# A change to a kernel

A Trainium2 kernel in raw Bass. Each change is traced through the code before it is run; then its result is given, and at the end why.

## The inputs

From the reference program:

~~~python
kernel_name = 'mk_recurrent_d2_jaxref_r8_03f8a8'
~~~

The reference program's inputs, by name, type and shape:

~~~text
L0_attn_x: float32 [8, 512, 128]
L0_attn_Wz: float32 [128, 128]
L0_attn_bz: float32 [128]
L0_attn_Wx: float32 [128, 128]
L0_attn_bx: float32 [128]
L0_attn_WB: float32 [128, 16]
L0_attn_bB: float32 [16]
L0_attn_WC: float32 [128, 16]
L0_attn_bC: float32 [16]
L0_attn_Wdt: float32 [128, 128]
L0_attn_bdt: float32 [128]
L0_attn_A_log: float32 [128, 16]
L0_attn_Wout: float32 [128, 128]
L0_attn_bout: float32 [128]
L0_ffn_router_w: float32 [8, 128]
L0_ffn_w1_w: float32 [8, 512, 128]
L0_ffn_w1_b: float32 [8, 512]
L0_ffn_w2_w: float32 [8, 128, 512]
L0_ffn_w2_b: float32 [8, 128]
L0_ffn_wg_w: float32 [8, 512, 128]
L0_ffn_wg_b: float32 [8, 512]
L1_attn_WQ: float32 [128, 128]
L1_attn_WK: float32 [128, 128]
L1_attn_WV: float32 [128, 128]
L1_ffn_w_ln1: float32 [128]
L1_ffn_Wq: float32 [128, 1024]
L1_ffn_Wkva: float32 [128, 48]
L1_ffn_Wkvb: float32 [16, 512]
L1_ffn_Wo: float32 [1024, 128]
L1_ffn_w_ln2: float32 [128]
L1_ffn_Wgate: float32 [128, 8]
L1_ffn_expert_bias: float32 [8]
L1_ffn_Wg: float32 [8, 128, 64]
L1_ffn_Wu: float32 [8, 128, 64]
L1_ffn_Wd: float32 [8, 64, 128]
L1_ffn_sWg: float32 [1, 128, 64]
L1_ffn_sWu: float32 [1, 128, 64]
L1_ffn_sWd: float32 [1, 64, 128]
~~~

## The kernel

This version passes the check below. Parts that the changes do not touch are left out, as marked.

~~~python
from contextlib import ExitStack
import numpy as np
import concourse.bass as bass
from concourse import mybir
ALU = mybir.AluOpType
ACT = mybir.ActivationFunctionType
AX = mybir.AxisListType.X
F32 = mybir.dt.float32
BF16 = mybir.dt.bfloat16
F32R = mybir.dt.float32r
U32 = mybir.dt.uint32
P = 128
B, L = 8, 512
J = L // P
NS = 16
E, FF = 8, 512
FT = FF // P
H, HP = 16, 8
ROPE, LAT = 32, 16
KD = ROPE + LAT + 1
I1 = 64
MT = E * I1 // P
EPS = 1e-5
MASKED = -1e30
T = B * J
ROWS = 2 * P
NW = (2 * B * L + E * (ROWS - 1)) // ROWS
NT = 2 * NW
XW = 3 * FF
XB = 2 * FF + P
XS = 2 * FF + 2 * FT
FETCHED = 8
WEIGHTS = [
# ... lines 34 to 38 left out
    ("before", [P, P]), ("ones", [P, P]), ("steps", [P, T]), ("tiles", [P, NT]),
# ... lines 40 to 44 left out
DRAM_ONLY = {"wexp", "bexp"}
SETUP_ONLY = {"mask", "mask_t", "wq", "wk", "wq_nope_t", "wkvb_t", "wo_nope", "a_log", "bz"}
LAYER0_ONLY = {"before", "ones", "steps", "tiles", "router0"}
DRAM_ONLY = {"wexp", "bexp", "cos", "sin", "sel_bc", "sel_comb", "sel_den", "wq_swap", "wk_swap"}
LATE = {"wq1", "wk1", "wv1", "wg1", "wu1", "wd1", "ln1", "ln2", "one_row", "wlat", "router1", "bias1"}
BROADCAST = {"bout", "bias1"}
FIRST = ("ident", "router0")
COUNTS = ("before", "ones", "steps", "tiles")
SCAN_PARTS = ("wdt", "wbc", "bdt", "bbc", "wx", "wz", "bx", "bz", "a_log", "wout", "bout")
OTHERS = ("wq_nope_t", "wkvb_t", "wo_nope", "mask", "mask_t", "wq", "wk", "lower")
KQ = KD - 1
PER = 2
NC = NS // PER
def two_layers(nc, x, w, out, xs, ys):
    with ExitStack() as ctx:
        def sb(name, shape, dt=F32):
            return ctx.enter_context(nc.sbuf_tensor(name, shape, dt))
        def sems(names, scope=ctx):
            return [scope.enter_context(nc.semaphore(n)) for n in names.split()]
        def sems_of_stage(names, scope, taken):
            first = stage_sems.num + 1 + len(taken)
            found = [scope.enter_context(nc.semaphore(n, num=first + i)) for i, n in enumerate(names.split())]
            taken += found
            return found
        c = {name: sb("c_" + name, shape) for name, shape in WEIGHTS
             if name not in SETUP_ONLY | LAYER0_ONLY | DRAM_ONLY}
        bank = [ctx.enter_context(nc.psum_tensor(f"bank{i}", [P, 2, L], F32)) for i in range(4)]
        def bk(i):
            return bank[i // 2][:, i % 2, :]
        ident16 = sb("ident16", [P, P], BF16)
        mask16 = sb("mask16", [P, P], BF16)
        mask_t16 = sb("mask_t16", [P, P], BF16)
# ... lines 77 to 86 left out
        scan = scan_tiles(nc, ctx)
        gate2 = sb("gate2", [P, 2, T])
        slot2 = sb("slot2", [P, 2, T], U32)
        bias_cols = nc.dram_tensor("bias_cols", (E, P, 2 * FT), F32, kind="Internal").ap()
        xnt_d = nc.dram_tensor("xn_turned", (B, P, L), F32, kind="Internal").ap()
        bc_d = nc.dram_tensor("scan_bc", (B, 2 * NS, L), F32, kind="Internal").ap()
        rec_d = nc.dram_tensor("head_recips", (B * 4, 32, 64), F32, kind="Internal").ap()
        gate_d = nc.dram_tensor("gates_turned", (B, E, L), F32, kind="Internal").ap()
        only0 = ctx.enter_context(ExitStack())
        expert_of = only0.enter_context(nc.sbuf_tensor("expert_of", [P, NW], U32))
        token_of = only0.enter_context(nc.sbuf_tensor("token_of", [P, NT], U32))
        bias16 = only0.enter_context(nc.sbuf_tensor("bias16", [P, E * P], BF16))
        bcol = only0.enter_context(nc.sbuf_tensor("bcol", [P, E * XB // P], F32))
        w2 = only0.enter_context(nc.sbuf_tensor("w2", [P, E * FF], F32))
        ones16 = only0.enter_context(nc.sbuf_tensor("ones16", [P, P], BF16))
        xn_t_all = only0.enter_context(nc.sbuf_tensor("xn_t_all", [P, B * L], F32))
        for name, shape in WEIGHTS:
            if name in LAYER0_ONLY:
                c[name] = only0.enter_context(nc.sbuf_tensor("c_" + name, shape, F32))
# ... lines 106 to 116 left out
def chain_of(eng, sem):
    count = [0]
    def link(ins):
        count[0] += 1
        ins.then_inc(sem, 1)
        eng.wait_ge(sem, count[0])
    return link
def span(taken):
    return range(taken[0].num, taken[0].num + len(taken))
def flat(t):
    return t.rearrange("p a b -> p (a b)")
SCAN_SEMS = ("sc_dtp sc_bcp sc_zp sc_xp sc_dtr sc_bc sc_bc_out sc_exp sc_parts sc_z sc_dt sc_u sc_a sc_ub sc_scan sc_hc sc_add sc_sum sc_yz "
             "sc_outp sc_rows sc_x")
def scan_tiles(nc, ctx):
    def sb(name, shape, dt=F32):
        return ctx.enter_context(nc.sbuf_tensor("sc_" + name, shape, dt))
    return dict(
        xn_t=sb("xn_t", [P, L]), relu_dt=sb("relu_dt", [P, L]), log_dt=sb("log_dt", [P, L]), dt=sb("dt", [P, L]),
        bc32=sb("bc32", [2 * NS, L]), z=sb("z", [P, L]), u=sb("u", [P, L]), a=sb("a", [P, 2, PER, L]),
        bc_wide=sb("bc_wide", [P, 2, 2, PER, L]),
        ub=sb("ub", [P, PER, L]), state=sb("state", [P, PER, L]), y=sb("y", [P, PER, L]), rows=sb("rows", [P, 3, J, P]))
def merged(t):
    return t.rearrange("p a b -> p (a b)")
class Scan:
    def __init__(self, nc, v, c, s, rows_in, bc_d, neg_a, half_bz):
        self.nc, self.v, self.c, self.s, self.rows_in = nc, v, c, s, rows_in
        self.bc_d, self.neg_a, self.half_bz = bc_d, neg_a, half_bz
    def project(self, what, to, xn_t):
        s, c = self.s, self.c
        weight, rows, sem = {"dt": (c["wdt"][:], P, "sc_dtp"), "bc": (c["wbc"][:, 0:2 * NS], 2 * NS, "sc_bcp"),
                             "x": (c["wx"][:], P, "sc_xp"), "z": (c["wz"][:], P, "sc_zp")}[what]
        self.nc.tensor.matmul(to[0:rows, :], weight, xn_t, start=True, stop=True).then_inc(s[sem], 1)
    def project_out(self, pe, b, to):
        pe.wait_ge(self.s["sc_yz"], b + 1)
        for j in range(J):
            last = self.nc.tensor.matmul(to[:, j * P:(j + 1) * P], self.v["z"][:, j * P:(j + 1) * P], self.c["wout"][:],
                                         start=True, stop=True)
        last.then_inc(self.s["sc_outp"], 1)
    def store_bc(self, sp, b):
        sp.wait_ge(self.s["sc_bc"], b + 1)
        sp.dma_start(self.bc_d[b], self.v["bc32"][:, :]).then_inc(self.s["sc_bc_out"], 16)
    def load_rows(self, eng, b, k, what):
        n = b * NC + k
        if k == 0:
            eng.wait_ge(self.s["sc_bc_out"], 16 * (b + 1))
        if n >= 2:
            eng.wait_ge(self.s["sc_ub" if what == 0 else "sc_hc"], n - 1)
        first = NS * what + PER * k
        eng.dma_start(self.v["bc_wide"][:, n % 2, what, :, :],
                      self.bc_d[b, first:first + PER, :].partition_broadcast(P)).then_inc(self.rows_in[what][n % 2], 16)
    def take_bc(self, act, b, at):
        act.wait_ge(self.s["sc_bcp"], b + 1)
        if b >= 1:
            act.wait_ge(self.s["sc_bc_out"], 16 * b)
        self.nc.scalar.activation(self.v["bc32"][:], at[0:2 * NS, :], ACT.Identity,
                                  bias=self.c["bbc"][0:2 * NS, :]).then_inc(self.s["sc_bc"], 1)
    def take_dt(self, act, b, at):
        af, v, s, c = self.nc.scalar.activation, self.v, self.s, self.c
        act.wait_ge(s["sc_dtp"], b + 1)
        if b >= 1:
            act.wait_ge(s["sc_dt"], b)
        af(v["log_dt"][:], at, ACT.Abs, bias=c["bdt"][:])
        af(v["relu_dt"][:], at, ACT.Relu, bias=c["bdt"][:]).then_inc(s["sc_dtr"], 1)
        act.wait_ge(s["sc_dtr"], b + 1)
        af(v["log_dt"][:], v["log_dt"][:], ACT.Exp, scale=-1.0).then_inc(s["sc_exp"], 1)
    def logarithm(self, act, b):
        act.wait_ge(self.s["sc_exp"], b + 1)
        self.nc.scalar.activation(self.v["log_dt"][:], self.v["log_dt"][:], ACT.Ln, bias=1.0).then_inc(self.s["sc_parts"], 1)
    def take_z(self, act, b, at):
        act.wait_ge(self.s["sc_zp"], b + 1)
        if b >= 1:
            act.wait_ge(self.s["sc_outp"], b)
        self.nc.scalar.activation(self.v["z"][:], at, ACT.Tanh, bias=self.half_bz[:], scale=0.5).then_inc(self.s["sc_z"], 1)
    def decay(self, act, b, k):
        n = b * NC + k
        if k == 0:
            act.wait_ge(self.s["sc_dt"], b + 1)
        if n >= 2:
            act.wait_ge(self.s["sc_scan"], n - 1)
        for j in range(PER):
            state = PER * k + j
            last = self.nc.scalar.activation(self.v["a"][:, n % 2, j, 1:L], self.v["dt"][:, 1:L], ACT.Exp,
                                             scale=self.neg_a[:, state:state + 1])
        last.then_inc(self.s["sc_a"], 1)
    def make_dt(self, dve, b):
        s, v = self.s, self.v
        dve.wait_ge(s["sc_parts"], b + 1)
        if b >= 1:
            dve.wait_ge(s["sc_a"], NC * b)
        self.nc.vector.tensor_tensor(v["dt"][:], v["relu_dt"][:], v["log_dt"][:], ALU.add).then_inc(s["sc_dt"], 1)
    def make_u(self, dve, b, at):
        s, v = self.s, self.v
        dve.wait_ge(s["sc_xp"], b + 1)
        dve.wait_ge(s["sc_dt"], b + 1)
        self.nc.vector.scalar_tensor_tensor(v["u"][:], at, self.c["bx"][:], v["dt"][:], ALU.add, ALU.mult).then_inc(s["sc_u"], 1)
    def take_x(self, act, b, at):
        act.wait_ge(self.s["sc_xp"], b + 1)
        if b >= 2:
            act.wait_ge(self.s["sc_u"], b)
        self.nc.scalar.activation(self.v["xn_t"][:], at, ACT.Identity, bias=self.c["bx"][:]).then_inc(self.s["sc_x"], 1)
    def multiply_u(self, dve, b):
        s, v = self.s, self.v
        dve.wait_ge(s["sc_x"], b)
        dve.wait_ge(s["sc_dt"], b + 1)
        self.nc.vector.tensor_tensor(v["u"][:], v["xn_t"][:], v["dt"][:], ALU.mult).then_inc(s["sc_u"], 1)
    def enter(self, dve, b, k):
        n, s, v = b * NC + k, self.s, self.v
        if k == 0:
            dve.wait_ge(s["sc_u"], b + 1)
            if b >= 1:
                dve.wait_ge(s["sc_add"], (NC - 1) * b)
        if k == 1:
            dve.wait_ge(s["sc_scan"], n)
        dve.wait_ge(self.rows_in[0][n % 2], 16 * (n // 2 + 1))
        if k >= 2:
            dve.wait_ge(s["sc_add"], (NC - 1) * b + k - 1)
        self.nc.vector.tensor_tensor(v["ub"][:], v["u"][:].unsqueeze(1).to_broadcast([P, PER, L]), v["bc_wide"][:, n % 2, 0, :, :],
                                     ALU.mult).then_inc(s["sc_ub"], 1)
    def step(self, dve, b, k):
        n, s, v = b * NC + k, self.s, self.v
        dve.wait_ge(s["sc_ub"], n + 1)
        dve.wait_ge(s["sc_a"], n + 1)
        self.nc.vector.tensor_tensor_scan(merged(v["state"][:]), merged(v["a"][:, n % 2, :, :]), merged(v["ub"][:]), 0.0,
                                          ALU.mult, ALU.add).then_inc(s["sc_scan"], 1)
    def weigh(self, dve, b, k):
        n, s, v = b * NC + k, self.s, self.v
        dve.wait_ge(s["sc_scan"], n + 1)
        if k == 0 and b >= 1:
            dve.wait_ge(s["sc_yz"], b)
        dve.wait_ge(self.rows_in[1][n % 2], 16 * (n // 2 + 1))
        to = v["ub"] if k >= 1 else v["y"]
        self.nc.vector.tensor_tensor(to[:], v["state"][:], v["bc_wide"][:, n % 2, 1, :, :], ALU.mult).then_inc(s["sc_hc"], 1)
    def add(self, dve, b, k):
        s, v = self.s, self.v
        dve.wait_ge(s["sc_hc"], b * NC + k + 1)
        if k >= 2:
            dve.wait_ge(s["sc_add"], (NC - 1) * b + k - 1)
        self.nc.vector.tensor_tensor(v["y"][:], v["y"][:], v["ub"][:], ALU.add).then_inc(s["sc_add"], 1)
    def gate(self, dve, b):
        s, v = self.s, self.v
        dve.wait_ge(s["sc_add"], (NC - 1) * (b + 1))
        self.nc.vector.tensor_tensor(v["y"][:, 1, :], v["y"][:, 0, :], v["y"][:, 1, :], ALU.add).then_inc(s["sc_sum"], 1)
        dve.wait_ge(s["sc_sum"], b + 1)
        dve.wait_ge(s["sc_z"], b + 1)
        self.nc.vector.scalar_tensor_tensor(v["z"][:], v["z"][:], 1.0, v["y"][:, 1, :], ALU.add, ALU.mult).then_inc(s["sc_yz"], 1)
    def finish(self, dve, b, at):
        dve.wait_ge(self.s["sc_outp"], b + 1)
        self.nc.vector.scalar_tensor_tensor(self.v["rows"][:, b % 3, :, :], at.rearrange("p (j d) -> p j d", j=J), 0.5,
                                            self.c["bout"][:].unsqueeze(1).to_broadcast([P, J, P]),
                                            ALU.mult, ALU.add).then_inc(self.s["sc_rows"], 1)
def route(nc, sems_of_stage, bk, c, x, xs, t):
    xn_t_all, eps = t["xn_t_all"], t["eps"]
    wq_kind, wk_kind, wvo, vaug, neg_a, w = (t[k] for k in "wq_kind wk_kind wvo vaug neg_a w".split())
    PARTS = 4
    taken = []
    with ExitStack() as own:
        def sb(name, shape, dt=F32):
            return own.enter_context(nc.sbuf_tensor(name, shape, dt))
# ... lines 275 to 289 left out
        slot = sb("slot", [P, T, E])
        n_tiles = sb("n_tiles", [P, E])
        first = sb("first", [P, E])
# ... lines 293 to 310 left out
        scan = t["scan_of"]
        x_v = x.rearrange("b (j p) d -> b p j d", p=P)
        with nc.Block() as block:
            @block.sync
            def _(sp):
                def load(name, sem):
                    src = w[name].partition_broadcast(P) if name in BROADCAST else w[name]
                    sp.dma_start(c[name][:, :], src).then_inc(sem, 16)
# ... lines 319 to 357 left out
                for table, name, first_half, second_half in tables:
                    for low in (0, 64):
                        sp.dma_start(table[low:low + 16, :], w[name][first_half, :]).then_inc(t["late_in"], 16)
                        sp.dma_start(table[low + 16:low + 32, :], w[name][second_half, :]).then_inc(t["late_in"], 16)
                        sp.dma_start(table[low + 32:low + 64, :], w[name][32:64, :]).then_inc(t["late_in"], 16)
                        late += 3
                for low in (0, 64):
                    for table, name, half in ((t["cos_q"], "cos", even), (t["sin_q"], "sin", odd)):
                        rows = w[name][half, :].unsqueeze(1).to_broadcast([16, 4, L])
                        sp.dma_start(table[low:low + 64, :], rows).then_inc(t["late_in"], 16)
                        late += 1
                sp.wait_ge(s["rows_out"], 16 * B)
# ... lines 370 to 494 left out
                g_.tensor_copy(t["ident16"][:], c["ident"][:])
                g_.tensor_copy(t["mask16"][:], c["mask"][:])
                g_.tensor_copy(t["mask_t16"][:], c["mask_t"][:])
# ... lines 498 to 533 left out
                link(v.tensor_scalar(order[:], c["tiles"][:, 0:E], -1.0, float(E), ALU.mult, ALU.add))
                dve.wait_ge(s["logits_ready"], 1)
                def of_row(col):
                    return small[:, :, col:col + 1].to_broadcast([P, T, E])
# ... lines 538 to 587 left out
                    v.tensor_tensor(at_tile[:, lo:hi, :, :], c["tiles"][:].unsqueeze(1).unsqueeze(1).to_broadcast(shape),
                                    tile_f[:, :, lo:hi].rearrange("p k i -> p i k").unsqueeze(3).to_broadcast(shape),
                                    ALU.is_equal).then_inc(s["tile_ready"], 1)
# ... lines 591 to 596 left out
                    link(v.tensor_tensor(reached[:, 0:n, :], c["tiles"][:, h:h + n].unsqueeze(2).to_broadcast([P, n, E]),
                                         first[:].unsqueeze(1).to_broadcast([P, n, E]), ALU.is_ge))
# ... lines 599 to 608 left out
SCAN_TILE, TILES_A_CHUNK = -1, 3
def experts0(nc, sems_of_stage, bk, c, xs, ys, t):
    w2, bias16, ones16, expert_of, wexp, bias_cols = t["w2"], t["bias16"], t["ones16"], t["expert_of"], t["w"]["wexp"], t["bias_cols"]
    xn_t_all, scan = t["xn_t_all"], t["scan_of"]
    taken = []
    with ExitStack() as own:
        def sb(name, shape, dt=F32):
            return own.enter_context(nc.sbuf_tensor(name, shape, dt))
        WB = 4
# ... lines 618 to 625 left out
        def inner(m):
            return ((0, 1), (2, 3), (6, 7))[m % 3]
# ... lines 628 to 631 left out
        def chunk_due(m):
            n, rest = divmod(m - SCAN_TILE, TILES_A_CHUNK)
            return (n // NC, n % NC) if rest == 0 and 0 <= n < SCANNED * NC else None
        def scan_due(m):
            at = chunk_due(m)
            return at[0] if at is not None and at[1] == 0 else None
        def turned(m):
            return min((m + 1) // 2 + 1, NW)
        with nc.Block() as block:
            @block.sync
            def _(sp):
                def stage(w):
                    if w >= WB:
                        sp.wait_ge(s["hid_ready"], 2 * (w - WB + 1))
                    e = sp.value_load(expert_of[0:1, w:w + 1], min_val=0, max_val=E - 1)
                    sp.dma_start(wst[:, w % WB, 0:2 * FF], wexp[:, bass.ds(e * XW, 2 * FF)]).then_inc(w_in[w % WB], 16)
                    sp.dma_start(wst[:, w % WB, 2 * FF:], bias_cols[bass.ds(e, 1)].rearrange("o p c -> (o p) c")).then_inc(w_in[w % WB], 16)
                def put(lo, hi):
                    sp.wait_ge(s["yrow_ready"], hi)
                    rows = ys[lo * ROWS:hi * ROWS]
                    sp.dma_start(rows.rearrange("(m p) d -> p m d", p=P), yrow[:, 2 * lo:2 * hi, :]).then_inc(s["y_out"], 16)
# ... lines 653 to 667 left out
                def turn_rows(w):
                    for m in (2 * w, 2 * w + 1):
                        pe.wait_ge(tokens_in[m % FETCHED], 16 * (m // FETCHED + 1))
                    if w >= 1:
                        pe.wait_ge(s["xcol_ready"], w)
                    for i in range(2):
                        last = nc.tensor.transpose(bk(4)[:, i * P:(i + 1) * P], xrow[:, 2 * w + i, :], c["ident"][:])
                    last.then_inc(s["xcol_psum"], 1)
# ... lines 676 to 739 left out
                def take_rows(w):
                    act.wait_ge(s["xcol_psum"], w + 1)
                    if w >= 3:
                        act.wait_ge(s["up_psum"], 2 * (w - 2))
                    af(xcol[:, w % 3, :], bk(4)[:, 0:ROWS], ACT.Copy).then_inc(s["xcol_ready"], 1)
                def take_outputs(w):
                    act.wait_ge(s["down_psum"], 2 * (w + 1))
                    af(flat(yrow[:, 2 * w:2 * w + 2, :]), bk(5)[:, 0:ROWS], ACT.Copy).then_inc(s["yrow_ready"], 1)
                def gelu(m):
                    act.wait_ge(s["gate_psum"], m + 1)
                    if m >= 3:
                        act.wait_ge(s["hid_ready"], m - 2)
                    w, part_of = divmod(m, 2)
                    for i in range(2):
                        f = 2 * FF + 2 * part_of + i
                        last = af(gel[:, m % 3, i, :], bk(inner(m)[0])[:, i * ROWS:(i + 1) * ROWS], ACT.Gelu,
                                  bias=wst[:, w % WB, f:f + 1])
                    last.then_inc(s["gel_ready"], 1)
                def take_beside(m):
                    if (b := scan_due(m + 12)) is not None and b >= 1:
                        scan.take_dt(act, b, beside)
                    if (b := scan_due(m + 10)) is not None and b >= 1:
                        scan.take_bc(act, b, beside)
                        scan.logarithm(act, b)
                    if (b := scan_due(m + 4)) is not None and b >= 1:
                        scan.take_x(act, b, beside)
                    if (b := scan_due(m - 6)) is not None and b >= 1:
                        scan.take_z(act, b, beside)
                def late(m):
                    at = chunk_due(m)
                    return m >= 2 and at is not None and at[1] % 2 == 0
# ... lines 771 to 791 left out
            @block.gpsimd
            def _(pool):
                for m in range(NT):
                    if m >= FETCHED:
                        pool.wait_ge(s["xcol_psum"], (m - FETCHED) // 2 + 1)
                    nc.gpsimd.indirect_dma_start(
                        out=xrow[:, m, :], out_offset=None, in_=xs[0:B * L],
# ... lines 799 to 809 left out
            def _(dve):
                v = nc.vector
                for m in range(SCAN_TILE, NT + 2):
# ... lines 813 to 817 left out
                        w, part_of = divmod(m, 2)
                        for i in range(2):
                            f = 2 * FF + FT + 2 * part_of + i
                            last = v.scalar_tensor_tensor(hid[:, m % 4, i, :], bk(inner(m)[1])[:, i * ROWS:(i + 1) * ROWS],
                                                          wst[:, w % WB, f:f + 1], gel[:, m % 3, i, :], ALU.add, ALU.mult)
                        last.then_inc(s["hid_ready"], 1)
                    if (b := scan_due(m - 4)) is not None and b >= 1:
                        scan.finish(dve, b - 1, beside)
                    if (at := chunk_due(m - 3)) is not None and at[1] >= 1:
                        scan.add(dve, *at)
                        if at[1] == NC - 1:
                            scan.gate(dve, at[0])
                    if (at := chunk_due(m)) is not None:
                        scan.enter(dve, *at)
                    if (at := chunk_due(m - 1)) is not None:
                        scan.step(dve, *at)
                    if (at := chunk_due(m - 2)) is not None:
                        scan.weigh(dve, *at)
                    if (b := scan_due(m + 4)) is not None and b >= 1:
# ... lines 837 to 843 left out
    def over(col):
        return small[:, :, col:col + 1].to_broadcast([P, n, E])
# ... lines 846 to 866 left out
SLOTS = 24
WHEN = dict(
# ... lines 869 to 873 left out
SCANNED, SCAN_START, SCAN_STRIDE = 3, -14, 4
SCAN_PIECES = {
# ... lines 876 to 882 left out
LEAD = 8
LAST_SLOT = SLOTS * B - 1
RING = 3
HEADS_KEPT = 4
ROWS_KEPT = 2
DENS, INVERT, SPREAD, TAKE = 7, 8, 8, 10
def layer1(nc, sems_of_stage, bk, bank, c, x, ys, out, t):
    vaug, wvo, scan, cos_k, sin_k, cos_q, sin_q = (t[k] for k in "vaug wvo scan_of cos_k sin_k cos_q sin_q".split())
# ... lines 891 to 893 left out
    with ExitStack() as own:
        def sb(name, shape, dt=F32):
            return own.enter_context(nc.sbuf_tensor(name, shape, dt))
# ... lines 897 to 931 left out
        def rows_of(tile):
            return tile[:].rearrange("p (j d) -> p j d", j=J)
# ... lines 934 to 945 left out
        key_groups = (((0, 0),), ((1, 0), (3, 3 * P)), ((2, 0),))
        KG = len(key_groups)
        query_groups = (((3, 0),), ((2, 0), (0, 3 * P)), ((1, 0),))
        def due(slot, what):
            b, rest = divmod(slot - WHEN[what], SLOTS)
            return b if rest == 0 and 0 <= b < B else None
        def late(slot, what):
            b = due(slot - 3, what)
            return b if b == B - 2 else b if (b := due(slot, what)) != B - 2 else None
        def query_rows(eng, b, tile, kind):
            m = 2 * b + tile
            if kind < 2:
                eng.wait_ge(s["rope_ready"], 2 * m + kind + 1)
            else:
                eng.wait_ge(s["lat_ready"], m + 1)
            if m >= 3 and kind == 0:
                eng.wait_ge(s["st_psum"], 12 * (m - 2))
            for par in range(2):
                low = 64 * par + 16 * kind
                eng.dma_start(q_all[low:low + 16, m % 3, :, :].bitcast(F32),
                             q_kind[64 * par:64 * par + 64, kind, :]).then_inc(q_in[tile], 16)
        def scan_start(b):
            return SCAN_START + SCAN_STRIDE * NC * (b - SCANNED)
        def scan_due(slot, what):
            for b in range(SCANNED, B):
                after, bank_of = SCAN_PIECES[scan_start(b) % SLOTS][what]
                if slot == scan_start(b) + after:
                    return b, bank_of
        def chunk_due(slot, after):
            n, rest = divmod(slot - after - SCAN_START, SCAN_STRIDE)
            return (SCANNED + n // NC, n % NC) if rest == 0 and 0 <= n < (B - SCANNED) * NC else None
        def quad_due(slot, after):
            quad, rest = divmod(slot - after, 6)
            return quad if rest == 0 and 0 <= quad < 4 * B else None
        QUADS, SLOT0, SLOT1 = 4 * B, -SLOTS - 6, SLOTS * B + SLOTS + 1
        with nc.Block() as block:
            @block.sync
            def _(sp):
                def fetch_x(b):
                    if b >= 3:
                        sp.wait_ge(s["out_ready"], b - 2)
                    sp.dma_start(xt[:, b % 3, :, :], x[b].rearrange("(j p) d -> p j d", p=P)).then_inc(s["x_in"], 16)
                def fetch_turned(b):
                    if b > SCANNED:
                        sp.wait_ge(scan.s["sc_zp"], b)
                    sp.dma_start(xn_ts[:, :], xnt_d[b]).then_inc(s["xts_in"], 16)
                def maximum_rows(quad):
                    sp.wait_ge(s["nmt_ready"], quad + 1)
                    pair = 2 * (quad % 2)
                    for par in range(2):
                        row = 64 * par + KQ
                        sp.dma_start(q_all[row:row + 1, quad // 2 % 3, pair:pair + 2, :].bitcast(F32).rearrange("o h (i w) -> o (h i) w", i=J),
                                     neg_max_t[2 * J * par:2 * J * (par + 1), quad % 2, :]).then_inc(max_in[quad % 2], 16)
                def denominators(quad):
                    sp.wait_ge(s["o_ready"], quad + 1)
                    if quad >= 1:
                        sp.wait_ge(s["recip_ready"], quad)
                    sp.dma_start(dens[:, :], o[LAT:P:32, quad % HEADS_KEPT, :]).then_inc(s["dens_in"], 16)
                def spread_reciprocals(quad):
                    sp.wait_ge(s["recip_ready"], quad + 1)
                    sp.dma_start(rec_d[quad], recs[:, :]).then_inc(s["rec_out"], 16)
                    sp.wait_ge(s["rec_out"], 16 * (quad + 1))
                    if quad >= 1:
                        sp.wait_ge(s["yn_ready"], quad)
                    row = rec_d[quad].rearrange("(h a) w -> h (a w)", h=4)
                    sp.dma_start(rec_wide[:, :], row.unsqueeze(1).to_broadcast([4, 32, L])).then_inc(s["rec_in"], 16)
                def spread_gates(b):
                    sp.wait_ge(s["gates_t_ready"], b + 1)
                    if b < B - 1:
                        rows = gate_d[b].rearrange("e (j w) -> j e w", j=J)
                        sp.dma_start(rows, gates_rows).then_inc(s["gates_out"], 16)
                    else:
                        sp.dma_start(gate_d[b], gates_t).then_inc(s["gates_out"], 16)
                    sp.wait_ge(s["gates_out"], 16 * (b + 1))
                    sp.wait_ge(s["av1_psum"], min(b + 2, B) - 1)
                    for half in range(2):
                        sp.dma_start(gate_wide[64 * half:64 * half + 64, :, :],
                                     gate_d[b, half:E:2, :].partition_broadcast(64)).then_inc(s["gates_in"], 16)
                def store(b):
                    sp.wait_ge(s["out_ready"], b + 1)
                    sp.dma_start(out[b].rearrange("(j p) d -> p j d", p=P), rows_of(ffn)).then_inc(s["stored"], 16)
# ... lines 1027 to 1059 left out
            def _(pe):
# ... lines 1061 to 1064 left out
                def claim(n, taker, count):
                    if n in held:
                        pe.wait_ge(*held[n])
                    held[n] = (taker, count)
                    return bk(n)
                def keep_clock(to, n):
                    for _ in range(n):
                        mm(to[:, 0:L], t["ident16"][:], t["mask16"][:].unsqueeze(1).to_broadcast([P, J, P]), start=True, stop=True)
                def scores(slot):
                    quad, r = divmod(slot, 6)
                    kg, pr = divmod(r, 2)
                    b, pair = quad // 4, 2 * (quad % 2) + pr
                    if r == 0:
                        pe.wait_ge(max_in[quad % 2], 32 * (quad // 2 + 1))
                        if quad % 4 == 0:
                            pe.wait_ge(s["kk_ready"], b + 1)
                    if slot >= 1:
                        pe.wait_ge(s["p_ready"], slot)
                    for kt, at in key_groups[kg]:
                        n = L - kt * P
                        for par in range(2):
                            rows = slice(64 * par, 64 * par + KD)
                            mm(bank[1][:, par, at:at + n], kk[rows, b % 2, kt * P:(kt + 1) * P],
                               q_all[rows, quad // 2 % 3, pair, kt * P:L].bitcast(F32), start=(at == 0), stop=False)
                def masked(to, table, starts):
                    if len(starts) == 1:
                        return mm(to[:, starts[0]:starts[0] + P], t["ident16"][:], table[:], start=False, stop=True)
                    first, second = (at // P for at in starts)
                    return mm(to.rearrange("p (a w) -> p a w", w=P)[:, first:second + 1:second - first, :], t["ident16"][:],
                              table[:].unsqueeze(1).to_broadcast([P, 2, P]), start=False, stop=True)
                def mask_scores(slot):
                    kg = slot % 6 // 2
                    for par in range(2):
                        last = masked(bank[1][:, par, :], t["mask_t16"], [at for _, at in key_groups[kg]])
                    last.then_inc(s["st_psum"], 1)
                def weigh(quad, kg):
                    b = quad // 4
                    pe.wait_ge(s["p_ready"], 6 * quad + 2 * kg + 2)
                    if kg == 0:
                        if quad >= 1:
                            pe.wait_ge(s["o_ready"], quad)
                        if quad % 4 == 0:
                            pe.wait_ge(s["vaug_ready"], b + 1)
                    for kt, at in key_groups[kg]:
                        for pr in range(2):
                            for par in range(2):
                                row = 32 * (2 * pr + par)
                                last = mm(bk(4)[row:row + 32, kt * P:L], vaug[:, b % 2, kt, :],
                                          probs[:, (6 * quad + 2 * kg + pr) % RING, par, at:at + L - kt * P],
                                          start=(kt == 0), stop=(kg == KG - 1))
                    last.then_inc(s["av_done"], 1)
                def maxima(quad, j):
                    pr, g = divmod(j, KG)
                    b, pair = quad // 4, 2 * (quad % 2) + pr
                    if quad == 0 and j < 2:
                        keep_clock(bk(3), 6 if j == 0 else 8)
                    if j == 0 and quad % 2 == 0:
                        pe.wait_ge(q_in[quad % 4 // 2], 96 * (b + 1))
                        pe.wait_ge(s["kr_ready"], b + 1)
                    if 6 * quad + j >= 1:
                        pe.wait_ge(s["max_used"], 6 * quad + j)
                    for i, at in query_groups[g]:
                        n = (i + 1) * P
                        for par in range(2):
                            rows = slice(64 * par, 64 * par + KQ)
                            mm(bank[0][:, par, at:at + n], q_all[rows, quad // 2 % 3, pair, i * P:(i + 1) * P], kr[rows, b % 2, 0:n],
                               start=(at == 0), stop=False)
                def mask_maxima(j):
                    for par in range(2):
                        last = masked(bank[0][:, par, :], t["mask16"], [at + i * P for i, at in query_groups[j % KG]])
                    last.then_inc(s["max_psum"], 1)
                def turn_maxima(quad):
                    pe.wait_ge(s["max_used"], 6 * (quad + 1))
                    to = claim(7, s["nmt_ready"], quad + 1)
                    tr(to[0:4 * J, 0:P], neg_max[:, quad % 2, :, :].rearrange("p h i -> p (h i)"), ident[:]).then_inc(s["nmt_psum"], 1)
                def rows_to_t(to, rows, sem):
                    for j in range(J):
                        last = tr(to[:, j * P:(j + 1) * P], rows[:, j, :], ident[:])
                    last.then_inc(s[sem], 1)
                def queries(b, tile):
                    if b == 0:
                        keep_clock(bk(3), 6 if tile == 0 else 8)
                    pe.wait_ge(s["xrt_ready"], b + 1)
                    for kind in range(2):
                        last = mm(claim(5 + kind, s["rope_used"], 2 * b + tile + 1), wq_kind[:, kind, tile, :], xr_t[:],
                                  start=True, stop=True)
                    last.then_inc(s["rope_psum"], 1)
                def latents(b, tile):
                    mm(claim(7, s["lat_ready"], 2 * b + tile + 1), wq_kind[:, 2, tile, :], xr_t[:],
                       start=True, stop=True).then_inc(s["lat_psum"], 1)
                def gate_part(b, n, to):
                    mm(claim(to, s["silu1_ready"], (MT + 1) * b + n + 1), c["wg1"][:, n * P:(n + 1) * P], xm_t[:],
                       start=True, stop=True).then_inc(s["g1_psum"], 1)
                def up_part(b, n, to):
                    mm(claim(to, s["hm1_ready"], (MT + 1) * b + n + 1), c["wu1"][:, n * P:(n + 1) * P], xm_t[:],
                       start=True, stop=True).then_inc(s["u1_psum"], 1)
                def down_part(b, j, to):
                    for n in range(MT + 1):
                        last = mm(to[:, j * P:(j + 1) * P], hm[:, n, j * P:(j + 1) * P], c["wd1"][:, n * P:(n + 1) * P],
                                  start=(n == 0), stop=(n == MT))
                    return last
                def last_reciprocals():
                    turned_dens = claim(6, s["den_ready"], 1)
                    wide = claim(7, s["yn_ready"], QUADS)
                    rows = o[:, (QUADS - 1) % HEADS_KEPT, :]
                    pe.wait_ge(s["o_ready"], QUADS)
                    for j in range(J):
                        last = mm(turned_dens[:, 4 * j:4 * j + 4], rows[:, j * P:(j + 1) * P], ident[:, LAT:P:32], start=True, stop=True)
# ... lines 1173 to 1177 left out
                            last = mm(wide[32 * h:32 * h + 32, j * P:(j + 1) * P], prob[:, j, h:h + 1].to_broadcast([P, 32]), ident[:],
                                      start=True, stop=True)
                    last.then_inc(s["rec_psum"], 1)
                    down_part(B - 2, 3, bk(5)).then_inc(s["moe_psum"], 1)
                scan.project_out(pe, SCANNED - 1, bk(2))
                for slot in range(SLOT0, SLOT1):
                    quad, j = divmod(slot + LEAD, 6)
                    if 0 <= slot < SLOTS * B:
                        scores(slot)
                    if 0 <= quad < QUADS:
                        maxima(quad, j)
                    if 0 <= slot < SLOTS * B:
                        mask_scores(slot)
                    if 0 <= quad < QUADS:
                        mask_maxima(j)
                    if slot % 2 == 0 and 2 <= slot <= SLOTS * B:
                        quad, kg = divmod(slot // 2 - 1, KG)
                        weigh(quad, kg)
                    if slot == LAST_SLOT + 1:
                        down_part(B - 2, 1, bk(5))
                        last_reciprocals()
                    if (quad := quad_due(slot, 6 - LEAD)) is not None:
                        turn_maxima(quad)
                    if (at := scan_due(slot, "out")) is not None:
# ... lines 1202 to 1264 left out
                    if (b := due(slot, "gates_b")) is not None:
                        gate_part(b, 3, 7)
                        gate_part(b, 4, 5)
                        if b == B - 1:
                            pe.wait_ge(s["gates_ready"], B)
                            pe.wait_ge(s["p_ready"], SLOTS * B)
                            for j in range(J):
                                last = tr(bank[1][0:E, 1, j * P:(j + 1) * P], gates[:, j, :], ident[:])
# ... lines 1273 to 1275 left out
                    if (b := due(slot, "ups_b")) is not None:
                        if b == B - 1:
                            pe.wait_ge(s["gates_t_ready"], B)
                            pe.wait_ge(s["max_used"], 6 * QUADS)
                            for n in range(MT):
                                for half in range(2):
# ... lines 1282 to 1343 left out
            def _(act):
                af = nc.scalar.activation
                def exponentials(slot):
                    kg = slot % 6 // 2
                    act.wait_ge(s["st_psum"], slot + 1)
                    if slot >= RING:
                        quad, r = divmod(slot - RING, 6)
                        act.wait_ge(s["av_done"], KG * quad + r // 2 + 1)
                    width = sum(L - kt * P for kt, _ in key_groups[kg])
                    af(probs[:, slot % RING, :, 0:width], bank[1][:, :, 0:width], ACT.Exp, scale=0.125).then_inc(s["p_ready"], 1)
                def take_quad(quad):
                    act.wait_ge(s["av_done"], KG * (quad + 1))
                    if quad >= HEADS_KEPT:
                        act.wait_ge(s["att_psum"], (quad - HEADS_KEPT) // 4 + 1)
                    af(o[:, quad % HEADS_KEPT, :], bk(4), ACT.Copy).then_inc(s["o_ready"], 1)
                def take_maxima(quad):
                    act.wait_ge(s["nmt_psum"], quad + 1)
                    if quad >= 2:
                        act.wait_ge(max_in[quad % 2], 32 * (quad // 2))
                    af(neg_max_t[:, quad % 2, :], bk(7)[0:4 * J, 0:P], ACT.Copy).then_inc(s["nmt_ready"], 1)
                def latents(b, tile):
                    act.wait_ge(s["lat_psum"], 2 * b + tile + 1)
                    if 2 * b + tile >= 1:
                        before = 2 * b + tile - 1
                        act.wait_ge(q_in[before % 2], 96 * (before // 2 + 1))
                        if tile == 0:
                            act.wait_ge(s["pt_psum"], 3 * b)
                    af(q_kind[:, 2, :], bk(7), ACT.Copy).then_inc(s["lat_ready"], 1)
                def silus(b, first, last_n, banks):
                    for n, at in zip(range(first, last_n), banks):
                        act.wait_ge(s["g1_psum"], (MT + 1) * b + n + 1)
                        if n == 0 and b >= 1:
                            act.wait_ge(s["moe_psum"], b)
                        af(hm[:, n, :], bk(at), ACT.Silu).then_inc(s["silu1_ready"], 1)
                for slot in range(SLOT0, SLOT1):
# ... lines 1379 to 1433 left out
                    if (b := due(slot, "gates_b")) is not None:
                        silus(b, 3, 5, (7, 5))
                        if b == B - 1:
                            act.wait_ge(s["gates_psum"], B)
                            act.wait_ge(s["gates_out"], 16 * (B - 1))
                            af(gates_t, bank[1][0:E, 1, :], ACT.Copy).then_inc(s["gates_t_ready"], 1)
                    if (b := due(slot, "turn_gates")) is not None and b < B - 1:
                        act.wait_ge(s["gates_psum"], b + 1)
# ... lines 1442 to 1444 left out
                    if (b := due(slot, "qk1")) is not None:
                        for n, to in ((0, q1), (1, k1)):
                            act.wait_ge(s["qk1_psum"], 2 * b + n + 1)
                            af(to[:], bk(5 + n), ACT.Copy, scale=(float(P) ** -0.5 if n == 0 else 1.0)).then_inc(s["qk1_ready"], 1)
                        act.wait_ge(s["v1_psum"], b + 1)
                        af(v1[:].rearrange("p j d -> p (j d)"), bk(7), ACT.Copy).then_inc(s["v1_ready"], 1)
# ... lines 1451 to 1465 left out
                            af(p1_t[:, g, 0:width], bk(5 + g)[:, 0:width], ACT.Copy).then_inc(s["pt_ready"], 1)
                    if (b := late(slot, "final")) is not None:
                        act.wait_ge(s["moe_ready"], b + 1)
                        af(ffn[:], x2[:].rearrange("p j d -> p (j d)"), ACT.Tanh, scale=0.5).then_inc(s["tanh_ready"], 1)
            @block.gpsimd
            def _(pool):
                link = chain_of(pool, s["pool_chain"])
                g_ = nc.gpsimd
                for slot in range(SLOT0, SLOT1):
                    if slot == SCAN_START - 7:
                        for k in range(2):
                            for what in range(2):
                                scan.load_rows(pool, SCANNED, k, what)
                    for what, ahead in ((0, 7), (1, 5)):
                        if (at := chunk_due(slot, -ahead)) is not None and at > (SCANNED, 1):
                            if at == (SCANNED, 2) and what == 0:
                                pool.wait_ge(q_in[0], 96)
                            scan.load_rows(pool, *at, what)
                    if (b := due(slot, "gather")) is not None:
                        if b == 1:
                            pool.wait_ge(s["grow_parts"], J)
                        elif b >= 2:
                            pool.wait_ge(s["grow_ready"], b - 1)
                        for j in range(J):
                            for k in range(2):
                                g_.indirect_dma_start(
                                    out=expert_out[:, k, j, :], out_offset=None, in_=ys,
                                    in_offset=bass.IndirectOffsetOnAxis(ap=t["slot2"][:, k, b * J + j:b * J + j + 1],
                                                                        axis=0)).then_inc(first_rows[j] if b == 0 else rows_gathered, 16)
                    if (b := due(slot, "roots")) is not None:
                        pool.wait_ge(s["var_ready"], b + 1)
                        link(g_.tensor_scalar(spread2[:], mv[:, :, 1], EPS, None, ALU.add))
                        g_.tensor_tensor(rstd[:], spread2[:], t["minus_half"][:], ALU.pow).then_inc(s["rstd_ready"], 1)
                        pool.wait_ge(s["rstd_ready"], b + 1)
                        link(g_.tensor_tensor(spread2[:], rstd[:], rstd[:], ALU.mult))
                        link(g_.tensor_tensor(spread2[:], spread2[:], mv[:, :, 1], ALU.mult))
                        link(g_.tensor_scalar(spread2[:], spread2[:], EPS, None, ALU.add))
                        g_.tensor_tensor(rrms[:], spread2[:], t["minus_half"][:], ALU.pow).then_inc(s["rrms_ready"], 1)
                    if (b := due(slot, "roots2")) is not None:
                        pool.wait_ge(s["ssq_ready"], b + 1)
                        link(g_.tensor_scalar(mean_sq[:], ssq[:], 1.0 / P, EPS, ALU.mult, ALU.add))
                        g_.tensor_tensor(rrms2[:], mean_sq[:], t["minus_half"][:], ALU.pow).then_inc(s["rrms2_ready"], 1)
            @block.vector
            def _(dve):
                link = chain_of(dve, s["dve_chain"])
                v = nc.vector
                def combine_first(j):
                    dve.wait_ge(first_rows[j], 32)
                    link(v.tensor_scalar(expert_out[:, 0, j, :], expert_out[:, 0, j, :], t["gate2"][:, 0, j:j + 1], None, ALU.mult))
                    v.scalar_tensor_tensor(expert_out[:, 0, j, :], expert_out[:, 1, j, :], t["gate2"][:, 1, j:j + 1],
                                           expert_out[:, 0, j, :], ALU.mult, ALU.add).then_inc(s["moe0_parts"], 1)
                def end_first(j):
                    dve.wait_ge(s["tanh0_parts"], j + 1)
                    v.scalar_tensor_tensor(grow0[:, j, :], grow0[:, j, :], 1.0, expert_out[:, 0, j, :], ALU.add, ALU.mult).then_inc(s["grow_parts"], 1)
                    dve.wait_ge(s["grow_parts"], j + 1)
                    link(v.scalar_tensor_tensor(grow0[:, j, :], t["scan"]["rows"][:, 0, j, :], 0.5, grow0[:, j, :], ALU.mult, ALU.mult))
                    link(v.tensor_tensor(xt[:, 0, j, :], xt[:, 0, j, :], grow0[:, j, :], ALU.add))
                    last = v.bn_stats(stats[:, j, :], xt[:, 0, j, :])
                    if j == J - 1:
                        link(last)
                def reduce_maxima(quad, j):
                    pr, g = divmod(j, KG)
                    dve.wait_ge(s["max_psum"], 6 * quad + j + 1)
                    if j == 0 and quad >= 2:
                        dve.wait_ge(s["nmt_psum"], quad - 1)
                    for i, at in query_groups[g]:
                        last = v.tensor_reduce(neg_max[:, quad % 2, pr:4:2, i], bank[0][:, :, at:at + (i + 1) * P],
                                               AX, ALU.max, negate=True)
                    last.then_inc(s["max_used"], 1)
                def rope(b, tile):
                    dve.wait_ge(s["rope_psum"], 2 * b + tile + 1)
# ... lines 1537 to 1552 left out
                def hidden(b, n, at):
                    dve.wait_ge(s["u1_psum"], (MT + 1) * b + n + 1)
                    dve.wait_ge(s["silu1_ready"], (MT + 1) * b + n + 1)
                    v.tensor_tensor(hm[:, n, :], bk(at), hm[:, n, :], ALU.mult).then_inc(s["hm1_ready"], 1)
                scan.finish(dve, SCANNED - 1, bk(2))
                for slot in range(SLOT0, SLOT1):
# ... lines 1559 to 1562 left out
                        scan.enter(dve, *at)
                    if (at := chunk_due(slot, 1)) is not None and at != (SCANNED, 1):
                        scan.step(dve, *at)
                    if (at := chunk_due(slot, 2)) is not None:
                        if at == (SCANNED, 1):
                            scan.step(dve, *at)
                        scan.weigh(dve, *at)
                        if at == (SCANNED, 0):
                            scan.enter(dve, SCANNED, 1)
                    if (at := chunk_due(slot, 3)) is not None and at[1] >= 1:
                        scan.add(dve, *at)
                    if (at := scan_due(slot, "gate")) is not None:
                        scan.gate(dve, at[0])
                    if slot == LAST_SLOT + 1:
                        dve.wait_ge(s["den_psum"], 1)
                        v.reciprocal(prob[:, :, 0:4], bk(6)[:, 0:4 * J].rearrange("p (j h) -> p j h", j=J)).then_inc(s["den_ready"], 1)
                        dve.wait_ge(s["rec_psum"], 1)
                        rows = o[:, (QUADS - 1) % HEADS_KEPT, :]
                        v.tensor_tensor(rows, rows, bk(7), ALU.mult).then_inc(s["yn_ready"], 1)
                    if (quad := quad_due(slot, INVERT)) is not None and quad < QUADS - 1:
                        dve.wait_ge(s["dens_in"], 16 * (quad + 1))
# ... lines 1584 to 1617 left out
                        link(v.scalar_tensor_tensor(grow0[:], t["scan"]["rows"][:, b % 3, :, :], 0.5, grow0[:], ALU.mult, ALU.mult))
# ... lines 1619 to 1715 left out
def shape_tables():
    rows = np.arange(P)
# ... lines 1718 to 1732 left out
    lower = np.tile((np.arange(E)[None, :] < np.arange(E)[:, None]).reshape(1, E * E), (P, 1))
# ... lines 1734 to 1736 left out
    tables = {
# ... lines 1738 to 1740 left out
        "steps": np.tile(np.arange(T) * P, (P, 1)), "tiles": np.tile(np.arange(NT), (P, 1)),
# ... lines 1742 to 1744 left out
    def column(a):
        return a.reshape(-1, 1)
    def padded(a, width):
        return np.concatenate([a, np.zeros((*a.shape[:-1], width - a.shape[-1]), a.dtype)], axis=-1)
# ... lines 1749 to 1757 left out
    def experts_in(routed, shared):
        r = routed.transpose(1, 0, 2).reshape(P, E * I1)
        return np.concatenate([r, padded(shared[0], P)], axis=1)
# ... lines 1761 to 1782 left out
def kernel(**inputs):
# ... lines 1784 to 1791 left out
    x_ap = nc.dram_tensor("in_x", padded_x.shape, F32, kind="ExternalInput").ap()
    w = {}
    for name, _ in WEIGHTS:
        arrays["in_" + name] = np.ascontiguousarray(given[name])
        w[name] = nc.dram_tensor("in_" + name, given[name].shape, F32, kind="ExternalInput").ap()
    out = nc.dram_tensor("out", x.shape, F32, kind="ExternalOutput").ap()
    xs = nc.dram_tensor("sorted_in", (NT * P, P), F32, kind="Internal").ap()
    ys = nc.dram_tensor("sorted_out", (NT * P, P), F32, kind="Internal").ap()
# ... lines 1800 to 1803 left out
~~~

## The check

Each version is built for the chip and then run in the instruction-level simulator with its race detector on. The run must end, and the outputs must be finite and agree with the reference within bounds. A version can fail by a data race, a semaphore race, a deadlock, NaN or inf, wrong values, a read of memory that it has not written, or a refusal by the build. The simulator fills memory that was never written with NaN and refuses most reads of bytes that still belong to an earlier tile.

## Change 1, to the kernel above

~~~diff
--- before.py
+++ after.py
@@ -1086,17 +1086,20 @@
                             rows = slice(64 * par, 64 * par + KD)
                             mm(bank[1][:, par, at:at + n], kk[rows, b % 2, kt * P:(kt + 1) * P],
                                q_all[rows, quad // 2 % 3, pair, kt * P:L].bitcast(F32), start=(at == 0), stop=False)
-                def masked(to, table, starts):
+                def masked(to, table, starts, half, start, stop):
+                    rows = slice(64 * half, 64 * half + 64)
                     if len(starts) == 1:
-                        return mm(to[:, starts[0]:starts[0] + P], t["ident16"][:], table[:], start=False, stop=True)
+                        return mm(to[:, starts[0]:starts[0] + P], t["ident16"][rows, :], table[rows, :], start=start, stop=stop)
                     first, second = (at // P for at in starts)
-                    return mm(to.rearrange("p (a w) -> p a w", w=P)[:, first:second + 1:second - first, :], t["ident16"][:],
-                              table[:].unsqueeze(1).to_broadcast([P, 2, P]), start=False, stop=True)
-                def mask_scores(slot):
-                    kg = slot % 6 // 2
-                    for par in range(2):
-                        last = masked(bank[1][:, par, :], t["mask_t16"], [at for _, at in key_groups[kg]])
-                    last.then_inc(s["st_psum"], 1)
+                    return mm(to.rearrange("p (a w) -> p a w", w=P)[:, first:second + 1:second - first, :], t["ident16"][rows, :],
+                              table[rows, :].unsqueeze(1).to_broadcast([64, 2, P]), start=start, stop=stop)
+                def mask_scores(slot, own):
+                    starts = [at for _, at in key_groups[slot % 6 // 2]]
+                    for half in range(2):
+                        par = half if own else 1 - half
+                        last = masked(bank[1][:, par, :], t["mask_t16"], starts, half, False, not own)
+                    if not own:
+                        last.then_inc(s["st_psum"], 1)
                 def weigh(quad, kg):
                     b = quad // 4
                     pe.wait_ge(s["p_ready"], 6 * quad + 2 * kg + 2)
@@ -1121,18 +1124,21 @@
                     if j == 0 and quad % 2 == 0:
                         pe.wait_ge(q_in[quad % 4 // 2], 96 * (b + 1))
                         pe.wait_ge(s["kr_ready"], b + 1)
-                    if 6 * quad + j >= 1:
-                        pe.wait_ge(s["max_used"], 6 * quad + j)
                     for i, at in query_groups[g]:
                         n = (i + 1) * P
                         for par in range(2):
                             rows = slice(64 * par, 64 * par + KQ)
                             mm(bank[0][:, par, at:at + n], q_all[rows, quad // 2 % 3, pair, i * P:(i + 1) * P], kr[rows, b % 2, 0:n],
-                               start=(at == 0), stop=False)
-                def mask_maxima(j):
-                    for par in range(2):
-                        last = masked(bank[0][:, par, :], t["mask16"], [at + i * P for i, at in query_groups[j % KG]])
-                    last.then_inc(s["max_psum"], 1)
+                               start=False, stop=False)
+                def mask_maxima(quad, j, own):
+                    if not own and 6 * quad + j >= 1:
+                        pe.wait_ge(s["max_used"], 6 * quad + j)
+                    starts = [at + i * P for i, at in query_groups[j % KG]]
+                    for half in range(2):
+                        par = half if own else 1 - half
+                        last = masked(bank[0][:, par, :], t["mask16"], starts, half, not own, own)
+                    if own:
+                        last.then_inc(s["max_psum"], 1)
                 def turn_maxima(quad):
                     pe.wait_ge(s["max_used"], 6 * (quad + 1))
                     to = claim(7, s["nmt_ready"], quad + 1)
@@ -1184,12 +1190,14 @@
                     quad, j = divmod(slot + LEAD, 6)
                     if 0 <= slot < SLOTS * B:
                         scores(slot)
+                        mask_scores(slot, True)
+                    if 0 <= quad < QUADS:
+                        mask_maxima(quad, j, False)
+                    if 0 <= slot < SLOTS * B:
+                        mask_scores(slot, False)
                     if 0 <= quad < QUADS:
                         maxima(quad, j)
-                    if 0 <= slot < SLOTS * B:
-                        mask_scores(slot)
-                    if 0 <= quad < QUADS:
-                        mask_maxima(j)
+                        mask_maxima(quad, j, True)
                     if slot % 2 == 0 and 2 <= slot <= SLOTS * B:
                         quad, kg = divmod(slot // 2 - 1, KG)
                         weigh(quad, kg)
~~~

### Trace

1. The hunks in order.
   - `masked` takes `half, start, stop` and uses rows `64*half:64*half+64` of `ident16` and of the table, so K falls from 128 to 64.
   - `mask_scores(slot, own)` makes two half masks per call in banks 2 and 3, and increments `st_psum` only on the `not own` call.
   - `maxima` loses its `max_used` wait and its `start=(at == 0)`.
   - `mask_maxima(quad, j, own)` gains the `max_used` wait and `start=not own` in banks 0 and 1, and increments `max_psum` on the `own` call.
   - The slot loop now runs scores, own score masks, other maxima masks, other score masks, maxima, own maxima masks.

2. Does each bank still get the full mask? With `own`, half 0 goes to par 0 and half 1 to par 1; otherwise half 0 goes to par 1 and half 1 to par 0. Par 0 therefore gets both halves, and so does par 1. Rows 0:64 of the identity give table rows 0 to 63 on outputs 0 to 63 and add zero to the rest. The other half mirrors this, so the sum is the former mask.

3. Shapes. `ident16[rows, :]` is [64, 128] and the table slice is [64, 128] or [64, 2, 128], both bf16. Both start at partition 0 or both at 64, and those are legal row positions. For key group 1 the starts are 0 and 384, so the slice `0:4:3` picks blocks 0 and 3. For query group 1 the starts are 2*128 = 256 and 384, so `2:4:1` picks blocks 2 and 3. All are legal.

4. Does the mask-first order in banks 0 and 1 lose values? The Trainium skill's PSUM page says that a first matmul clears the written bits of its whole bank over the quadrants written, and that a later one adds where the bit is set and overwrites where it is clear.
   - Group 0: the mask sets columns 384:512, then `maxima` covers 0:512. It overwrites 0:384 and adds on the rest.
   - Group 1: the mask sets 256:512; the two products cover 0:384 and 384:512.
   - Group 2: the mask sets 128:256; the product covers 0:256.

   M is 128, so all four quadrants are cleared. Each par has its own bank, so one start cannot clear the other's bits. Masked entries stay near -1e30 and finite. The values hold.

5. Does the moved wait leave a write ahead of a reader? `mask_maxima(quad, j, False)` is the first writer of banks 0 and 1 in a trip. It waits for `max_used` at `6 * quad + j`: none for trip 0, 1 for trip 1, 191 for the last. The DVE reduction increments `max_used` after its read, so the earlier group is safe. `turn_maxima` and its count are unaltered.

6. Can the waits now lock? Formerly the order was the `p_ready` wait, the `max_used` wait, then the `st_psum` increment. It still is. The `q_in` and `kr_ready` waits moved after that increment, which only relaxes it. `st_psum` counts one a slot, 1 to 192, and `max_psum` one a trip, 1 to 192. No cycle appears.

7. The first trip is slot -8, quad 0, j 0. Banks 0 and 1 are now written before the `q_in` and `kr_ready` waits. Did those guard an earlier user of these banks? The early users are partly left out, so this stays open and carries no verdict. `keep_clock` writes bank 3 while no score group is open.

8. The half masks put two different row tiles into one bank. What separates them? The skill's PSUM page warns that different row tiles may not access one bank at the same time, that software must keep them apart, and that such writes raise a collision or give wrong sums. Its TensorE page says that matmuls in distinct row groups run concurrently, starting about 4 ns apart. Program order of starts and completions is therefore no separation. Call rows 0:64 T0 and rows 64:128 T1.

9. Middle trip, slot 20. The order is own scores T0 to bank 2, T1 to bank 3; other maxima T0 to bank 1, T1 to bank 0; other scores T0 to bank 3, T1 to bank 2; maxima T0 to bank 0, T1 to bank 1. Between T1 on bank 3 and T0 on bank 3 stands a T1 matmul on bank 0, which needs T1's array rows first. Between T1 on bank 0 and T0 on bank 0 stands T1 on bank 2. Each swap has a spacer on the tile concerned, though no semaphore.

10. Early trip, slot -6: quad 0, j 2, query group 2. The score calls are skipped because the slot is negative. `mask_maxima(0, 2, False)` issues T0 to bank 1, then T1 to bank 0, each 128 columns. `maxima(0, 2)` has `j < 2` false, so there is no `keep_clock`; `j == 0` is false, so there is no wait. Its first product is par 0: T0 to bank 0. T0 is free as soon as its bank 1 mask has streamed, while T1 began its bank 0 mask only a few ns later. Two row tiles then write bank 0 over all four quadrants together. The `max_used` wait stands before both and orders neither. Slots -6 to -3 share this shape.

11. Last trips: `slot + LEAD` reaches 192 at slot 184, so quad is 32 and the maxima calls end. In slots 184 to 191 own scores T1 to bank 3 is followed directly by other scores T0 to bank 3. The spacer is gone there too. In the former code the mask used all 128 rows, occupied both tiles, and so followed each row-tiled product.

12. Weighing. Values, bits, shapes and counters close. The first fault met is at slot -6: bank 0 is written from T1 and T0 with nothing between them, and slots 184 to 191 repeat it in bank 3. The doubt is whether the simulator's detector tells row tiles apart; if it takes TensorE's queue as order enough, the version would pass. The forecast is a PSUM bank conflict between matmuls of different row tiles.

Verdict before the run: it fails with a data race (chance of passing: 42 in 100).

### Result

The version failed with a data race.

~~~text
PsumBankConflict: PSUM bank conflict (core 0): PE WRITE(bank0) and the earlier PE WRITE(bank0) both use PSUM bank 0, partitions 0-31, and nothing orders them: the earlier instruction is PE instruction #1013 and engine PE is only synchronized with PE instructions through #1000. PSUM collision: two Tensor Engine matmuls from different row tiles (stationary operands at SBUF partitions 64 and 0, tiling mode 64x128) write the same PSUM bank quadrant (partitions 0-127 and 0-127) without ordering. The PE array runs different row tiles of one tiling mode concurrently; on trn2 this is NRT error 1004 (PSUM_COLLISION) at 4 or more fp32 columns per matmul and silently wrong sums at 1-2 columns.
Prior Instruction I-7157 :  PE Matmult out=[dt.float32@bank0_set+384:[[1024, 128], [1, 128]]] in=[dt.bfloat16@mask16_set+8192:[[128, 64], [1, 128]], dt.bfloat16@ident16_set+8192:[[128, 64], [1, 128]]] start_tensor_calc=True stop_tensor_calc=False tile_size=(64, 128) tile_position=(64, 0) 
Current Instruction I-7166 :  PE Matmult wait:S[l1_kr_ready]>=1 out=[dt.float32@bank0_set:[[1024, 128], [1, 512]]] in=[dt.float32r@kr_set:[[1024, 48], [1, 512]], dt.float32r@q_all_set+384:[[6144, 48], [1, 128]]] start_tensor_calc=False stop_tensor_calc=False tile_size=(64, 128) tile_position=(0, 0) 
~~~

## Trying a fix

Step 10 found this fault, but the message shows it earlier, at slot -8: #1013 is the T1 mask at bank0+384, then the T0 product on 0:512. PE is synchronized only through #1000, so neither `keep_clock` nor step 9's spacers order a swap. Each needs a completion wait.

~~~diff
--- before.py
+++ after.py
@@ -1087,4 +1087,8 @@
                             mm(bank[1][:, par, at:at + n], kk[rows, b % 2, kt * P:(kt + 1) * P],
                                q_all[rows, quad // 2 % 3, pair, kt * P:L].bitcast(F32), start=(at == 0), stop=False)
+                opened = [0]
+                def half_done(last):
+                    opened[0] += 1
+                    last.then_inc(s["rec_psum"], 1)
                 def masked(to, table, starts, half, start, stop):
                     rows = slice(64 * half, 64 * half + 64)
@@ -1096,8 +1100,12 @@
                 def mask_scores(slot, own):
                     starts = [at for _, at in key_groups[slot % 6 // 2]]
+                    if not own:
+                        pe.wait_ge(s["rec_psum"], opened[0])
                     for half in range(2):
                         par = half if own else 1 - half
                         last = masked(bank[1][:, par, :], t["mask_t16"], starts, half, False, not own)
-                    if not own:
+                    if own:
+                        half_done(last)
+                    else:
                         last.then_inc(s["st_psum"], 1)
                 def weigh(quad, kg):
@@ -1125,4 +1133,5 @@
                         pe.wait_ge(q_in[quad % 4 // 2], 96 * (b + 1))
                         pe.wait_ge(s["kr_ready"], b + 1)
+                    pe.wait_ge(s["rec_psum"], opened[0])
                     for i, at in query_groups[g]:
                         n = (i + 1) * P
@@ -1140,4 +1149,6 @@
                     if own:
                         last.then_inc(s["max_psum"], 1)
+                    else:
+                        half_done(last)
                 def turn_maxima(quad):
                     pe.wait_ge(s["max_used"], 6 * (quad + 1))
@@ -1585,5 +1596,5 @@
                         dve.wait_ge(s["den_psum"], 1)
                         v.reciprocal(prob[:, :, 0:4], bk(6)[:, 0:4 * J].rearrange("p (j h) -> p j h", j=J)).then_inc(s["den_ready"], 1)
-                        dve.wait_ge(s["rec_psum"], 1)
+                        dve.wait_ge(s["rec_psum"], 2 * SLOTS * B + 1)
                         rows = o[:, (QUADS - 1) % HEADS_KEPT, :]
                         v.tensor_tensor(rows, rows, bk(7), ALU.mult).then_inc(s["yn_ready"], 1)
~~~

The second half mask of each opening call now raises `rec_psum`, and TensorE waits for the full count before either bank pair changes row tile, also in trips without scores or without maxima. The openings number 192 + 192, so the final `rec_psum` increment is the 385th, which VectorE awaits. The remaining risks are a left-out use of `rec_psum` and a left-out guard that relied on the old order. Both look unlikely. Chance of passing: 84 in 100.

The patched version stopped with an error in the simulator.

~~~text
RuntimeError: I-7167: start=False matmul into bank0 accumulates into some of its elements and overwrites others (their has_written bits differ): an earlier matmul of the group wrote a different footprint
~~~

### A second try, on top of the first

The collision report is gone; another fault that it hid now shows. In trip 0 the opening half mask starts the group and sets written bits only on bank0 columns 384:512. The first product after it covers 0:512 with `start=False`, so it overwrites 0:384 and adds on 384:512, and the simulator refuses that mix. The change set this off by moving the mask ahead and replacing `start=(at == 0)` with `start=False`. Groups 1 and 2 repeat it: product 0:384 over a mask at 256:384, and 0:256 over 128:256. Each product has to be cut at `i * P`, where its masked block begins, so that each matmul meets equal bits. This keeps the mask first; restoring `start` would clear the mask's bits and lose it. Score products come before their masks and need no cut.

~~~diff
--- before.py
+++ after.py
@@ -1138,6 +1138,8 @@
                         for par in range(2):
                             rows = slice(64 * par, 64 * par + KQ)
-                            mm(bank[0][:, par, at:at + n], q_all[rows, quad // 2 % 3, pair, i * P:(i + 1) * P], kr[rows, b % 2, 0:n],
-                               start=False, stop=False)
+                            for lo, hi in ((0, i * P), (i * P, n)):
+                                if lo < hi:
+                                    mm(bank[0][:, par, at + lo:at + hi], q_all[rows, quad // 2 % 3, pair, i * P:(i + 1) * P],
+                                       kr[rows, b % 2, lo:hi], start=False, stop=False)
                 def mask_maxima(quad, j, own):
                     if not own and 6 * quad + j >= 1:
~~~

Every left piece now meets only clear bits and overwrites, while every 128-column block meets only set bits and adds. For `i` equal to 0 the left piece is empty and skipped. The score product at column 384 already overwrites clear bits with `start=False`, so that form is accepted. Counts and waits stay as they are. What remains is a left-out guard that relied on the old order, or a left-out user of `rec_psum`. Chance of passing: 83 in 100.

The patched version passed the check.

The pass confirms that both refusals are gone. The first edit cures the collision with `rec_psum` waits, and the cut answers the simulator's refusal. "before either bank pair changes row tile" is too wide: back swaps between groups rest on `p_ready` and `max_used`. The first edit's "nor step 9's spacers" goes beyond the message, which shows only `keep_clock`: no run tried those spacers without the new waits. The second score halves also await the maxima opening, which writes other banks and is no part of their swap. The sole use of `rec_psum` was guessed; nothing ran on a chip.

## Why change 1 failed

The rule comes from the messages and the Trainium skill's PSUM page: different row tiles may not write one bank and quadrant at once, and software must keep them apart. Before the change each bank took its 64x128-mode writes in these groups from one row tile: `par` 0 from row 0, `par` 1 from row 64.

The second fault has a rule of its own. In an accumulation group like this kernel's, the simulator refuses a `start=False` matmul that would add to some elements and overwrite others. Before the change the first product opened the bank and the mask covered only columns already written. The PSUM page lets a chip decide element by element, so there the uncut product would likely have given the right sums (not run).

A chip would likely be harmed by the first fault. At slot -6 no `keep_clock` intervenes, and the adjacent writes are 128 and 256 columns wide; the page gives error 1004 from 4 columns up (not run).

The trace in hindsight. Step 10 decided it, with step 8's rule: T1's mask on bank 0 followed by T0's product on bank 0.

Step 12 is false in "The first fault met is at slot -6": the message places it at slot -8, the trip step 7 left without a verdict. Step 10's slots -6 to -3 hold; slots -2 and -1, which are quad 1 with j 0 and 1, share the shape too.

Step 4 applied the chip's element-by-element rule and listed the mixed footprints itself, "It overwrites 0:384 and adds on the rest". The simulator refuses that mix, so step 12's "Values, bits, shapes and counters close" is false for the check. The trace did not foresee this second fault.

The first result settles step 12's doubt: the detector tells row tiles apart. Step 9's spacers rest on a guess about array timing; the checker did not accept even `keep_clock` as order. Step 7's earlier users are partly on left-out lines, but the patched version keeps the moved guards and passes. Step 11's end of run was never tested without the new waits.

To carry over. When a matmul is split into half-row operands, list for each PSUM bank the start rows of all its writers. Two row tiles of one mode in one bank and quadrant need explicit ordering, not mere program order. When a mask is moved ahead of its product, compare their column footprints too: in an accumulation group like this kernel's, the simulator refuses a matmul that adds to some elements and overwrites others.
